# A change to a kernel

A Trainium2 kernel in raw Bass. Each change is traced through the code before it is run; then its result is given, and at the end why.

## The inputs

From the reference program:

~~~python
kernel_name = 'mk_lm_tower_d2_tok_ids768_r4_847d4d'
~~~

The reference program's inputs, by name, type and shape:

~~~text
x: int32 [64, 128]
itok_BS_0_255: int32 [64, 128]
mask_BS_i1_0: int32 [64, 128]
itok_BS_0_511: int32 [64, 128]
L0_tok_word_table: float32 [7500, 192]
L0_tok_demo_table: float32 [64, 192]
L0_tok_posi_table: float32 [128, 192]
L0_tok_seg_table: float32 [2, 192]
L0_tok_ln_gamma: float32 [192]
L0_tok_ln_beta: float32 [192]
L0_attn_Wqkv_w: float32 [576, 192]
L0_attn_Wqkv_b: float32 [576]
L0_attn_Wproj_w: float32 [192, 192]
L0_attn_Wproj_b: float32 [192]
L0_ffn_gate_w: float32 [192, 4]
L0_ffn_gate_b: float32 [4]
L0_ffn_gate_center: float32 [4]
L0_ffn_w1: float32 [4, 192, 768]
L0_ffn_b1: float32 [4, 768]
L0_ffn_w2: float32 [4, 768, 192]
L0_ffn_b2: float32 [4, 192]
L1_attn_W_in: float32 [768, 192]
L1_attn_conv_w: float32 [384, 4]
L1_attn_conv_b: float32 [384]
L1_attn_W_xproj: float32 [44, 384]
L1_attn_W_dt: float32 [384, 12]
L1_attn_b_dt: float32 [384]
L1_attn_A_log: float32 [384, 16]
L1_attn_D_param: float32 [384]
L1_attn_W_out: float32 [192, 384]
L1_ffn_router_w: float32 [192, 8]
L1_ffn_router_b: float32 [8]
L1_ffn_w1: float32 [8, 192, 768]
L1_ffn_b1: float32 [8, 768]
L1_ffn_w2: float32 [8, 768, 192]
L1_ffn_b2: float32 [8, 192]
~~~

## The kernel

This version passes the check below. Parts that the changes do not touch are left out, as marked.

~~~python
from contextlib import ExitStack
import concourse.bass as bass
from concourse import mybir
ALU = mybir.AluOpType
ACT = mybir.ActivationFunctionType
AX = mybir.AxisListType.X
F32 = mybir.dt.float32
BF16 = mybir.dt.bfloat16
I32 = mybir.dt.int32
U32 = mybir.dt.uint32
P = 128
B = 64
C = 192
CR = C - P
G = 4
NG = B // G
TOK = G * P
HEADS, HD = 12, 16
RG = 4
HC = HEADS // RG
HID = 768
HK = HID // P
E0, E1 = 4, 8
BIG = 1.0e10
class Phase(ExitStack):
    def __init__(self, nc):
        super().__init__()
        self.nc, self.sems = nc, []
# ... lines 29 to 34 stand in the diff
            starts = [n for n in nums if n - 1 not in nums]
            ends = [n + 1 for n in nums if n + 1 not in nums]
            with self.nc.Block() as block:
                @block.gpsimd
                def _(pool):
                    for a, b in zip(starts, ends):
                        pool.sem_clear(range(a, b))
        return super().__exit__(*exc)
def stand_alone(eng, go):
    eng.sem_inc(go, 1)
class LayerNorm:
    def __init__(self, nc, ctx, name, eps, K):
        self.nc, self.eps, self.const, self.go = nc, eps, K.mhalf, K.go
        sb = lambda n, s: ctx.enter_context(nc.sbuf_tensor(f"{name}_{n}", s, F32))
        sem = lambda n: ctx.sem(f"{name}_{n}")
# ... lines 50 to 55 left out
    def stats(self, dve, g, src):
        for j in range(G):
            dve.bn_stats(self.bn[:, j, :], src(j)).then_inc(self.bn_done, 1)
        for j in range(G):
            dve.wait_ge(self.bn_done, g * G + j + 1)
            stand_alone(dve, self.go)
            dve.bn_aggr(self.mv[:, j, :], self.bn[:, j, :]).then_inc(self.mv_done, 1)
    def rstd(self, pool, g):
        pool.wait_ge(self.mv_done, g * G + G)
        stand_alone(pool, self.go)
        pool.tensor_scalar(self.ve[:, :], self.mv[:, :, 1], self.eps, None, ALU.add).then_inc(self.eps_done, 1)
        pool.wait_ge(self.eps_done, g + 1)
        pool.tensor_tensor(self.rs[:, :], self.ve[:, :], self.const[:, 0:G], ALU.pow).then_inc(self.rs_done, 1)
    def normalise(self, dve, g, src, dst, done):
        dve.wait_ge(self.rs_done, g + 1)
        for j in range(G):
            dve.tensor_scalar(dst(j), src(j), self.mv[:, j, 0:1], self.rs[:, j:j + 1],
                              ALU.subtract, ALU.mult).then_inc(done, 1)
def constants(nc, ctx, A):
    sb = lambda n, s, dt=F32: ctx.enter_context(nc.sbuf_tensor(n, s, dt))
    sem = lambda n: ctx.sem(n)
    K = type("Constants", (), {})()
    K.ident = sb("ident", [P, P])
    K.identb = sb("identb", [P, P], BF16)
# ... lines 80 to 85 stand in the diff
        def _(pool):
            pool.memset(K.ident[:, :], 0.0).then_inc(zeroed, 1)
            pool.memset(K.identb[:, :], 0.0).then_inc(zeroed, 1)
            pool.memset(K.mhalf[:, :], -0.5)
            pool.memset(K.ones[:, :], 1.0)
            pool.wait_ge(zeroed, 2)
            for t in (K.ident, K.identb):
                pool.affine_select(out=t[:, :], in_=t[:, :], compare_op=ALU.not_equal, fill=1.0, base=0,
                                   pattern=[[-1, P]], channel_multiplier=1)
    return K
def attention_phase(nc, A, H, bank, K, X):
    with Phase(nc) as ctx:
        sb = lambda n, s, dt=F32: ctx.enter_context(nc.sbuf_tensor(n, s, dt))
        sem = lambda n: ctx.sem(n)
# ... lines 100 to 110 left out
        idx = sb("idx", [P, G], I32)
# ... lines 112 to 119 left out
        zTa, zTb = sb("zTa", [P, TOK]), sb("zTb", [CR + 1, TOK])
        V = [sb(f"V{i}", [P, G, HEADS, 32]) for i in range(2)]
        qT = [sb(f"qT{i}", [P, HC, TOK]) for i in range(2)]
        NE = 4
        mx = sb("mx", [P, NE, HC])
        S = sb("S", [P, NE, HC, P])
        ST = sb("ST", [P, NE, HC, P])
        OT = sb("OT", [P, 2, HC, P])
        ri = sb("ri", [P, 2, HEADS])
        at = sb("at", [P, 2, C])
        aTa, aTb = sb("aTa", [P, 2, P]), sb("aTb", [CR + 1, 2, P])
        ln_e = LayerNorm(nc, ctx, "ln_e", 1e-12, K)
        ln_a = LayerNorm(nc, ctx, "ln_a", 1e-5, K)
        CUTS = 12
# ... lines 134 to 140 stand in the diff
        s_qps, s_q = sem("qps_ready"), sem("q_ready")
        s_sc, s_mx, s_sub, s_exp = sem("scores_ready"), sem("max_ready"), sem("sub_ready"), sem("exp_ready")
        s_pT, s_pTc, s_pv = sem("probsT_ready"), sem("probsT_copied"), sem("pv_ready")
        s_OT, s_O, s_V = sem("heads_copied"), sem("heads_back"), sem("V_cleared")
        s_ri, s_at, s_aT, s_aTc = sem("rowsum_inv"), sem("att_ready"), sem("attT_ready"), sem("attT_copied")
        s_pr, s_out = sem("proj_ready"), sem("res_ready")
        OB = (5, 2)
# ... lines 148 to 152 left out
            def _(pool):
                pool.memset(wqp_a[:, :], 0.0).then_inc(cleared, 1)
                pool.memset(wqp_b[:, :], 0.0).then_inc(cleared, 1)
                pool.memset(mask[:, :, :], 0.0).then_inc(cleared, 1)
                pool.iota(col_i[:, :], pattern=[[0, 2]], base=0, channel_multiplier=1).then_inc(cleared, 1)
                pool.wait_ge(cleared, 4)
                pool.affine_select(out=mask[:, :, :], in_=mask[:, :, :], compare_op=ALU.is_ge,
                                   fill=-4.0 * BIG, base=0, pattern=[[0, HC], [-1, P]], channel_multiplier=1).then_inc(cleared, 1)
                pool.wait_ge(cleared, 5)
                pool.iota(col_i[64:128, 1:2], pattern=[[0, 1]], base=0, channel_multiplier=1).then_inc(cleared, 1)
                pool.wait_ge(cleared, 6)
                pool.tensor_copy(col[:, :], col_i[:, :])
            @block.vector
            def _(dve):
                for v in V:
                    dve.memset(v[:, :, :, :], 0.0).then_inc(s_V, 1)
                dve.wait_ge(s_V, 2)
                for v in V:
                    dve.memset(v[:, :, :, HD:HD + 1], 1.0)
                dve.memset(zeros[:, :], 0.0).then_inc(s_zeros, 1)
                dve.memset(mul3[:, :], 3.0).then_inc(mul3_set, 1)
                dve.memset(zTb[CR:CR + 1, :], 1.0)
                dve.memset(aTb[CR:CR + 1, :, :], 1.0)
                dve.wait_ge(mul3_set, 1)
                dve.memset(mul3[64:66, :], 1.0)
# ... lines 178 to 198 left out
        with nc.Block() as block:
# ... lines 200 to 214 left out
            first = lambda g: isinstance(g, int) and g == 0
            def ids_front(sp, g):
                if not isinstance(g, int) or g > 0:
                    sp.wait_ge(s_onehot, g * 2)
                sl = bass.ds(g * TOK, TOK)
# ... lines 220 to 223 left out
            def _(sp):
                ids_front(sp, 0)
                sp.wait_ge(s_zeros, 1)
                rows = X.rearrange("(q p r) c -> q p (r c)", q=CUTS, p=P)
                for q in range(CUTS):
                    sp.dma_start(rows[q, :, :], zeros[:, :]).then_inc(s_clr, 16)
                with sp.Fori(1, NG) as g:
                    ids_front(sp, g)
                sp.wait_ge(s_clr, 16 * CUTS)
# ... lines 233 to 252 left out
            def _(pool):
                pool_front(pool, 0)
                with pool.Fori(1, NG) as g:
                    pool_front(pool, g)
            def dve_front(dve, g):
                later = not isinstance(g, int) or g > 0
# ... lines 259 to 307 left out
            def dve_residual(dve, g, j):
# ... lines 309 to 312 left out
                hs = H[:, bass.ds(g * G + j, 1), :]
# ... lines 314 to 324 left out
            def _(dve):
                for step in dve_front(dve, 0).values():
                    step()
                every_group(dve, dve_body)
# ... lines 329 to 383 left out
            def _(act):
                act_keep(act, 0)
                act_zT(act, 0)
                for k in range(HC + 2):
                    act_q(act, 0, 0, k)
                every_group(act, act_body)
            def pe_embed(pe, g):
                later = not isinstance(g, int) or g > 0
# ... lines 392 to 394 left out
                for b in range(2):
                    for j in (2 * b, 2 * b + 1):
                        o = bank[:, 6 + b, (j % 2) * C:(j % 2 + 1) * C]
                        sl = slice(j * P, (j + 1) * P)
                        pe.matmul(o, oh_p[:, sl], posi_t[:, :], start=True, stop=False)
                        mm = pe.matmul(o, oh_d[:, sl], ds_t[:, :], start=False, stop=True)
                    mm.then_inc(s_embps, 1)
            def pe_zT(pe, g):
                pe.wait_ge(s_z, g * G + G)
                pe.wait_ge(s_emb, g * 2 + 2)
                for j in range(G):
                    mm = pe.transpose(bank[:, 6, j * P:(j + 1) * P], z[:, j, 0:P], K.ident[:, :])
                mm.then_inc(s_zTps, 1)
                for j in range(G):
                    mm = pe.transpose(bank[0:CR, 7, j * P:(j + 1) * P], z[:, j, P:C], K.ident[:, :])
                mm.then_inc(s_zTps, 1)
            def pe_q(pe, g, k):
# ... lines 412 to 419 left out
                else:
                    for j in (2 * (k - HC), 2 * (k - HC) + 1):
                        o = bank[:, 6 + k % 2, (j % 2) * C:(j % 2 + 1) * C]
                        sl = slice(j * P, (j + 1) * P)
                        pe.matmul(o, zTa[:, sl], wq_a[:, :], start=True, stop=False)
                        mm = pe.matmul(o, zTb[:, sl], wq_b[:, :], start=False, stop=True)
                    mm.then_inc(s_qps, 1)
            def pe_scores(pe, g, u, i):
# ... lines 428 to 434 left out
                for c in range(HC):
                    q = qT[i][32 * r:32 * r + HD, c, j * P:(j + 1) * P]
                    mm = pe.matmul(bank[:, u % 2, c * P:(c + 1) * P], q, q, start=False, stop=(c == HC - 1))
                mm.then_inc(s_sc, 1)
            def pe_probsT(pe, g, u):
# ... lines 440 to 443 left out
                for c in range(HC):
                    mm = pe.transpose(bank[:, 3 + u % 2, c * P:(c + 1) * P], S[:, u % NE, c, :], K.ident[:, :])
                mm.then_inc(s_pT, 1)
            def pe_pv(pe, g, u, i):
# ... lines 448 to 454 left out
                for c in range(HC):
                    h = RG * c + r
                    mm = pe.matmul(bank[32 * r:32 * r + 32, OB[j % 2], c * P:(c + 1) * P], V[i][:, j, h, :], ST[:, u % NE, c, :],
# ... lines 458 to 460 left out
            def pe_O(pe, g, j):
                pe.wait_ge(s_OT, g * G + j + 1)
                for c in range(HC):
                    mm = pe.transpose(bank[:, OB[j % 2], c * P:(c + 1) * P], OT[:, j % 2, c, :], K.ident[:, :])
                mm.then_inc(s_O, 1)
            def pe_aT(pe, g, j):
                pe.wait_ge(s_at, g * G + j + 1)
                pe.transpose(bank[:, OB[j % 2], 0:P], at[:, j % 2, 0:P], K.ident[:, :])
                pe.transpose(bank[0:CR, OB[j % 2], P:2 * P], at[:, j % 2, P:C], K.ident[:, :]).then_inc(s_aT, 1)
# ... lines 470 to 493 left out
            def _(pe):
                pe_embed(pe, 0)
                pe_zT(pe, 0)
# ... lines 497 to 509 stand in the diff
            sb2 = lambda n, s, dt=F32: c2.enter_context(nc.sbuf_tensor(f"{name}_{n}", s, dt))
            Z = sb2("Z", [P, B, C])
# ... lines 512 to 531 stand in the diff
                for dst, src in ((gw_a[:, :], A[name + "_gate"][0:P, :]), (gw_b[0:CR, :], A[name + "_gate"][P:C, :]),
                                 (gw_b[CR:CR + 1, :], A[name + "_gate_b"])):
# ... lines 534 to 599 stand in the diff
        sem = lambda n: ctx.sem(f"{name}q_{n}")
        tri = sb("tri", [P, P])
        irow = sb("irow", [P, 64], I32)
        row = sb("row", [P, 64])
        prio, lim, cen = sb("prio", [P, E]), sb("lim", [P, NJ]), sb("cen", [P, E])
        keep = sb("keep", [P, E, B])
        m = sb("m", [P, 2, B])
        pm = sb("pm", [P, B])
        oh = sb("oh", [P, 2, E, B])
# ... lines 609 to 618 left out
        s_dif, s_exp, s_all, s_rank, s_step = sem("margin_ready"), sem("exp_ready"), sem("choice_ready"), sem("ranks_ready"), sem("dve_step")
        def over_e(x):
            return x.rearrange("p e t -> p t e")
        with nc.Block() as block:
            @block.gpsimd
            def _(pool):
                pool.memset(tri[:, :], 1.0).then_inc(s_tri, 1)
                pool.iota(irow[:, :], pattern=[[1, 64]], base=0, channel_multiplier=0).then_inc(s_tri, 1)
                pool.wait_ge(s_tri, 2)
                pool.affine_select(out=tri[:, :], in_=tri[:, :], compare_op=ALU.is_gt, fill=0.0, base=0,
                                   pattern=[[1, P]], channel_multiplier=-1).then_inc(s_row, 1)
                pool.tensor_copy(row[:, :], irow[:, :]).then_inc(s_row, 1)
            if center:
                @block.sync
                def _(sp):
                    sp.dma_start(cen[:, :], A[center].partition_broadcast(P)).then_inc(s_cen, 16)
            @block.scalar
            def _(act):
                if top == 2:
                    act.wait_ge(s_dif, 1)
                    act.activation(ew[:, :], posf[:, :], ACT.Exp).then_inc(s_exp, 1)
            @block.tensor
            def _(pe):
                pe.wait_ge(s_all, 1)
                pe.wait_ge(s_row, 2)
                a = Aall[:, :, :].rearrange("p e t -> p (e t)")
                pe.matmul(bank[:, 0, 0:E * B], tri[:, :], a, start=True, stop=True)
                pe.matmul(bank[:, 1, 0:E * B], K.ones[:, :], a, start=True, stop=True).then_inc(s_rank, 1)
            @block.vector
            def _(dve):
# ... lines 649 to 694 left out
                step(dve.tensor_tensor_scan(tincl[:, :], one[:, :], tiles[:, :], 0.0, ALU.mult, ALU.add))
                step(dve.tensor_tensor(tbase[:, :], tincl[:, :], tiles[:, :], ALU.subtract))
                step(dve.scalar_tensor_tensor(pos[:, :, :], tbase[:, :].unsqueeze(2).to_broadcast([P, E, B]), float(TOK),
                                              pos[:, :, :], ALU.mult, ALU.add))
                for k in range(top):
                    step(dve.tensor_tensor(tmp[:, :, :], oh[:, k, :, :], pos[:, :, :], ALU.mult))
                    step(dve.reduce_sum(posf[:, :], over_e(tmp[:, :, :]), AX))
                    step(dve.tensor_copy(pos_i[:, k, :], posf[:, :]))
                step(dve.tensor_tensor(exc[:, :, :], row[0:1, 0:NT].unsqueeze(2).to_broadcast([1, NT, E]),
# ... lines 704 to 717 stand in the diff
            if not isinstance(i, int) or i > 0:
                pool.wait_ge(s_sc[b], i * n_dma)
            pool.tensor_copy(idx[b][:, :, :], pos_i[:, :, bass.ds(g * G, G)]).then_inc(s_idx, 1)
            pool.wait_ge(s_idx, g + 1)
            pool.wait_ge(s_st, g + 1)
            pool.sem_inc(s_alone, 1)
            for j in range(G):
                for k in range(top):
                    pool.indirect_dma_start(X, bass.IndirectOffsetOnAxis(idx[b][:, k, j:j + 1].bitcast(U32), 0),
                                            st[b][:, j, :], None).then_inc(s_sc[b], 16)
        s_alone = sem("stand_alone")
        with nc.Block() as block:
            @block.scalar
            def _(act):
                def pair(i):
                    for b in range(2):
                        if not isinstance(i, int) or i > 0:
                            act.wait_ge(s_sc[b], i * n_dma)
                            act.sem_inc(s_alone, 1)
                        act.copy(st[b][:, :, :], Z[:, bass.ds(i * (2 * G) + b * G, G), :]).then_inc(s_st, 1)
                pair(0)
                with act.Fori(1, NG // 2) as i:
                    pair(i)
            @block.gpsimd
            def _(pool):
                for b in range(2):
                    scatter(pool, 0, b)
                with pool.Fori(1, NG // 2) as i:
                    for b in range(2):
                        scatter(pool, i, b)
                for b in range(2):
                    pool.wait_ge(s_sc[b], NG // 2 * n_dma)
def expert_tiles(nc, name, A, bank, K, NT, ex_i, X, Y):
    with Phase(nc) as ctx:
        sb = lambda n, s, dt=F32: ctx.enter_context(nc.sbuf_tensor(f"{name}t_{n}", s, dt))
        sem = lambda n: ctx.sem(f"{name}t_{n}")
        two = range(2)
        w1a, w1b = [sb(f"w1a{b}", [P, HID]) for b in two], [sb(f"w1b{b}", [CR + 1, HID]) for b in two]
        w2, b2 = [sb(f"w2{b}", [P, HK, C]) for b in two], [sb(f"b2{b}", [P, C]) for b in two]
        x = [sb(f"x{b}", [P, G, C]) for b in two]
# ... lines 758 to 764 stand in the diff
        Yv = Y.rearrange("(s p j) c -> p s (j c)", p=P, j=G)
        W1, B1, W2, B2 = (A[f"{name}_{n}"] for n in ("w1", "b1", "w2", "b2"))
        YB = (5, 6)
        def tiles(step):
            step(0, 0)
            step(0, 1)
            yield 1, NT // 2
            if NT % 2:
                step(NT // 2, 0)
# ... lines 774 to 778 left out
        with nc.Block() as block:
            @block.sync
            def _(sp):
                def load(i, b):
                    s = i * 2 + b
                    e = sp.value_load(ex_i[0:1, bass.ds(s, 1)], min_val=0, max_val=A[f"{name}_w1"].shape[0] - 1)
                    if not isinstance(i, int) or i > 0:
                        sp.wait_ge(s_xTps, s * 2 - 2)
                    sp.dma_start(x[b][:, :, :].rearrange("p j c -> p (j c)"),
                                 Xv[:, bass.ds(s, 1), :].rearrange("p s n -> p (s n)")).then_inc(s_x[b], 16)
                    if not isinstance(i, int) or i > 0:
                        sp.wait_ge(s_y, (s - 1) * G)
                    sp.dma_start(w1a[b][:, :], W1[bass.ds(e, 1), 0:P, :].rearrange("a k n -> k (a n)")).then_inc(s_w[b], 16)
                    sp.dma_start(w1b[b][0:CR, :], W1[bass.ds(e, 1), P:C, :].rearrange("a k n -> k (a n)")).then_inc(s_w[b], 16)
                    sp.dma_start(w1b[b][CR:CR + 1, :], B1[bass.ds(e, 1), :]).then_inc(s_w[b], 16)
                    sp.dma_start(w2[b][:, :, :], W2[bass.ds(e, 1), :, :].rearrange("a (m p) c -> p (a m) c", p=P)).then_inc(s_w[b], 16)
# ... lines 795 to 797 left out
            def _(pool):
                def store(i, b):
                    s = i * 2 + b
                    pool.wait_ge(s_y, s * G + G)
                    pool.dma_start(Yv[:, bass.ds(s, 1), :].rearrange("p s n -> p (s n)"),
                                   y[b][:, :, :].rearrange("p j c -> p (j c)")).then_inc(s_yout[b], 16)
                run(pool, store)
                for b in two:
                    pool.wait_ge(s_yout[b], 16 * ((NT + 1 - b) // 2))
# ... lines 807 to 842 left out
            def _(act):
                def gelus(i, b):
                    s = i * 2 + b
                    if not isinstance(i, int) or i > 0:
                        act.wait_ge(s_yps, s * G - G)
                    for m in range(HK):
                        act.wait_ge(s_h, s * HK + m + 1)
                        act.activation(h[b][:, m, :], bank[:, 2 + m % 3, :], ACT.Gelu).then_inc(s_gelu, 1)
                run(act, gelus)
            @block.tensor
            def _(pe):
                def transposes(i, b):
                    s = i * 2 + b
                    pe.wait_ge(s_x[b], i * 16 + 16)
                    if not (isinstance(i, int) and i == 0 and b == 0):
                        pe.wait_ge(s_xT, s * 2)
                    for j in range(G):
                        mm = pe.transpose(bank[:, 0, j * P:(j + 1) * P], x[b][:, j, 0:P], K.ident[:, :])
                    mm.then_inc(s_xTps, 1)
                    for j in range(G):
                        mm = pe.transpose(bank[0:CR, 1, j * P:(j + 1) * P], x[b][:, j, P:C], K.ident[:, :])
                    mm.then_inc(s_xTps, 1)
                def first(i, b):
# ... lines 866 to 875 left out
                def second(i, b):
                    s = i * 2 + b
                    pe.wait_ge(s_gelu, s * HK + HK)
                    for j in range(G):
                        if j >= 2 or not (isinstance(i, int) and i == 0 and b == 0):
                            pe.wait_ge(s_y, s * G + j - 1)
                        for m in range(HK):
                            mm = pe.matmul(bank[:, YB[j % 2], 0:C], h[b][:, m, j * P:(j + 1) * P], w2[b][:, m, :],
                                           start=(m == 0), stop=(m == HK - 1))
                        mm.then_inc(s_yps, 1)
# ... lines 886 to 890 left out
                with pe.Fori(1, NT // 2) as i:
# ... lines 892 to 894 left out
                    first(i, 0)
                    transposes(i, 1)
                    second(i, 0)
                first(NT // 2 - 1, 1)
                if NT % 2:
                    transposes(NT // 2, 0)
                second(NT // 2 - 1, 1)
# ... lines 902 to 918 stand in the diff
                    g = i * 2 + b
                    if not isinstance(i, int) or i > 0:
                        pool.wait_ge(s_add, (g - 1) * adds)
                    pool.tensor_copy(idx[b][:, :, :], pos_i[:, :, bass.ds(g * G, G)]).then_inc(s_idx, 1)
                    pool.wait_ge(s_idx, g + 1)
                    pool.sem_inc(s_alone, 1)
                    for j in range(G):
                        for k in range(top):
                            pool.indirect_dma_start(yg[b][:, j, k, :], None, Y,
                                                    bass.IndirectOffsetOnAxis(idx[b][:, k, j:j + 1].bitcast(U32), 0)).then_inc(s_g[b], 16)
# ... lines 929 to 934 left out
            def _(dve):
                def add(i, b):
                    g = i * 2 + b
                    dve.wait_ge(s_g[b], i * n_dma + n_dma)
                    if top == 1:
                        hs = H[:, bass.ds(g * G, G), :]
                        dve.tensor_tensor(hs, hs, yg[b][:, :, 0, :], ALU.add).then_inc(s_add, 1)
                        return
                    for k in range(top):
                        for j in range(G):
                            hs = H[:, bass.ds(g * G + j, 1), :].rearrange("p a c -> p (a c)")
                            if k:
                                dve.wait_ge(s_add, g * adds + j + 1)
                            dve.scalar_tensor_tensor(hs, yg[b][:, j, k, :], wgt[:, k, bass.ds(g * G + j, 1)], hs,
                                                     ALU.mult, ALU.add).then_inc(s_add, 1)
                for b in range(2):
                    add(0, b)
# ... lines 952 to 958 stand in the diff
        two = range(2)
        DC, NS, TAPS, R = 3, 16, 4, 12
        BC = 2 * NS
        MID, LO, HI, DT = 0, BC, 2 * BC, 3 * BC
# ... lines 963 to 965 left out
        win_a, win_b = sb("win_a", [P, 2 * DC * P]), sb("win_b", [CR, 2 * DC * P])
        cw, cb = sb("cw", [P, DC, TAPS]), sb("cb", [P, DC])
        wx, wdt = sb("wx", [P, DC, DT + R]), sb("wdt", [DT + R, DC * P])
        bdt, Ac, Dp = sb("bdt", [P, DC]), sb("Ac", [P, DC, NS]), sb("Dp", [P, DC])
        wo = sb("wo", [P, DC, C])
        zTa, zTb = sb("zTa", [P, TOK]), sb("zTb", [CR, TOK])
        xp = sb("xp", [P, DC, G, PW])
# ... lines 973 to 978 stand in the diff
        parts = [sb(f"parts{d}", [DT, TOK], BF16) for d in two]
        r = sb("r", [P, DC, TOK])
        dt = [sb(f"dt{d}", [P, DC, TOK]) for d in two]
        u = [sb(f"u{d}", [P, DC, TOK]) for d in two]
        e, w1 = dt, u
        gz = sb("gz", [P, DC, TOK])
        ys = sb("ys", [P, DC, TOK])
        Bs = [sb(f"Bs{b}", [P, TOK]) for b in two]
        dA = [sb(f"dA{b}", [P, FL + 1]) for b in two]
        dBx = [sb(f"dBx{b}", [P, FL + 1]) for b in two]
        h = [sb(f"h{b}", [P, FL + 1]) for b in two]
        NPR = 4
        pr = [sb(f"pr{b}", [P, DC, TOK]) for b in range(NPR)]
        ln = LayerNorm(nc, ctx, "m_ln", 1e-5, K)
        loaded, cleared, s_Ac = sem("loaded"), sem("cleared"), sem("A_ready")
        s_z, s_zTps, s_zT = sem("z_ready"), sem("zTps_ready"), sem("zT_ready")
        s_xps, s_xp, s_zps, s_zc, s_gz = sem("xps_ready"), sem("xp_ready"), sem("zps_ready"), sem("z_copied"), sem("gate_ready")
        s_cvps, s_cv, s_xc, s_pjps, s_part = (sem(n) for n in ("convps_ready", "conv_ready", "xc_ready", "pjps_ready", "part_steps"))
        s_pdt, s_rem, s_lo = sem("pdt_ready"), sem("rem_ready"), sem("lo_ready")
# ... lines 998 to 1003 stand in the diff
        def data(t):
            return t[:, 0:FL].rearrange("p (c b t) -> p c b t", c=DC, b=G)[:, :, :, 1:L1]
        def seqs(t):
            return t[:, :, :].rearrange("p c (b t) -> p c b t", b=G)
        with nc.Block() as block:
            @block.sync
            def _(sp):
# ... lines 1011 to 1020 left out
                ):
                    sp.dma_start(dst, src).then_inc(loaded, 16)
            @block.scalar
            def _(act):
                act.wait_ge(loaded, 16 * 13)
                act.activation(Ac[:, :, :], Ac[:, :, :], ACT.Exp).then_inc(s_Ac, 1)
            @block.vector
            def _(dve):
                for b in two:
                    dve.memset(dA[b][:, :], 0.0)
                    dve.memset(dBx[b][:, :], 0.0)
                dve.memset(xp[:, :, :, :], 0.0)
                dve.wait_ge(loaded, 16 * 13)
                for c in range(DC):
                    for k in range(TAPS):
                        dve.tensor_scalar(dg[:, c, k, :], K.ident[:, :], cw[:, c, k:k + 1], None, ALU.mult)
                dve.wait_ge(s_Ac, 1)
                dve.tensor_scalar(Ac[:, :, :], Ac[:, :, :], -1.0, None, ALU.mult)
            @block.gpsimd
            def _(pool):
                pool.memset(E3[:, :], 0.0).then_inc(s_dg, 1)
                for i, o in enumerate((MID, LO, HI)):
                    pool.wait_ge(s_dg, i + 1)
                    pool.affine_select(out=E3[o:o + BC, :], in_=E3[o:o + BC, :], compare_op=ALU.not_equal, fill=1.0,
                                       base=0, pattern=[[-1, BC]], channel_multiplier=1).then_inc(s_dg, 1)
        def chain(g, d, norm=True, first=False):
            q = g * 2 + d
            static = isinstance(g, int)
            gl = g + d
            hh = lambda j: H[:, bass.ds(gl * G + j, 1), :].rearrange("p a c -> p (a c)")
            def pe_conv(pe, c):
# ... lines 1052 to 1059 left out
                for k in range(TAPS):
                    o = k if d == 0 else 2 * (TAPS - 1) - k
                    mm = pe.matmul(bank[:, 7 - c % 2, :], dg[:, c, k, :], xp[:, c, :, o:o + P], start=(k == 0), stop=(k == TAPS - 1))
# ... lines 1063 to 1075 left out
            def pe_proj(pe):
                pe.wait_ge(s_xc, q + 1)
                for c in range(DC):
                    mm = pe.matmul(bank[0:DT + R, 6, :], wx[:, c, :], xc[d][:, c, :], start=(c == 0), stop=(c == DC - 1))
# ... lines 1080 to 1115 left out
            def act_e(act):
# ... lines 1117 to 1122 left out
                act.activation(w1[d][:, :, :], e[d][:, :, :], ACT.Identity, bias=K.ones[:, 0:1]).then_inc(s_w1, 1)
# ... lines 1124 to 1127 left out
            def pool_er(pool):
                pool.wait_ge(s_e, q + 1)
                pool.tensor_tensor(r[:, :, :], r[:, :, :], e[d][:, :, :], ALU.add).then_inc(s_er, 1)
            def dve_dt(dve):
                dve.wait_ge(s_ln, q + 1)
                dve.scalar_tensor_tensor(w1[d][:, :, :], w1[d][:, :, :], -1.0, dt[d][:, :, :], ALU.add, ALU.subtract).then_inc(s_nc, 1)
                dve.wait_ge(s_nc, q + 1)
                dve.wait_ge(s_er, q + 1)
                dve.tensor_tensor(dt[d][:, :, :], r[:, :, :], w1[d][:, :, :], ALU.subtract).then_inc(s_sp, 1)
# ... lines 1137 to 1145 stand in the diff
                if not first:
                    pe.wait_ge(s_abs, (q + 1) * 2 * DC)
                for j in range(G):
                    mm = pe.transpose(bank[:, 6, j * P:(j + 1) * P], z[:, j, 0:P], K.ident[:, :])
                mm.then_inc(s_zTps, 1)
                for j in range(G):
                    mm = pe.transpose(bank[0:CR, 7, j * P:(j + 1) * P], z[:, j, P:C], K.ident[:, :])
                mm.then_inc(s_zTps, 1)
            def act_zT(act):
                if not first:
                    act.wait_ge(s_zps, gl * DC)
                act.wait_ge(s_zTps, gl * 2 + 1)
                act.copy(zTa[:, :], bank[:, 6, :]).then_inc(s_zT, 1)
                act.wait_ge(s_zTps, gl * 2 + 2)
                act.copy(zTb[:, :], bank[0:CR, 7, :]).then_inc(s_zT, 1)
            def pe_in(pe, c):
                s_ps, s_used = (s_xps, s_xp) if d == 0 else (s_zps, s_zc)
                if c == 0:
                    pe.wait_ge(s_zT, g * 2 + 2)
# ... lines 1165 to 1171 left out
                pe.matmul(o, win_b[:, m], zTb[:, :], start=False, stop=True).then_inc(s_ps, 1)
            def act_in(act, c):
                v = bank[:, 6 + c % 2, :]
                if d == 0:
# ... lines 1176 to 1178 left out
                    act.copy(xp[:, c, :, TAPS - 1:TAPS - 1 + P], v.rearrange("p (b t) -> p b t", b=G)).then_inc(s_xp, 1)
                else:
# ... lines 1181 to 1183 left out
                    act.copy(gz[:, c, :], v).then_inc(s_zc, 1)
            def pool_xs(pool):
                pool.wait_ge(s_xc, q + 1)
                if not static or g > 0:
                    pool.wait_ge(s_ops, g * 2)
                pool.tensor_tensor(ys[:, :, :], xc[0][:, :, :], xc[1][:, :, :], ALU.add).then_inc(s_xs, 1)
            W = {"pe": [], "act": [], "dve": [], "pool": []}
            def put(eng, unit, f, *a):
# ... lines 1192 to 1198 stand in the diff
            if d == 0:
                put("act", 0, act_zT)
            put("pe", 0, pe_in, 0); put("pe", 0, pe_in, 1)
            put("act", 2, act_in, 0); put("act", 2, act_in, 1)
            put("pe", 2, pe_in, 2); put("pe", 3, pe_conv, 0)
            put("act", 4, act_in, 2); put("act", 5, act_conv, 0)
            put("pe", 4, pe_conv, 1); put("pe", 5, pe_conv, 2)
            put("act", 6, act_conv, 1); put("act", 7, act_conv, 2); put("act", 7, act_xc)
# ... lines 1207 to 1249 left out
        def pe_sum(pe, g, d, n):
# ... lines 1251 to 1254 left out
            for c in range(DC):
                mm = pe.matmul(bank[:, c, :], K.ident[:, :], pr[n % NPR][:, c, :], start=(d == 0 and n == 0),
# ... lines 1257 to 1308 left out
        def pe_out(pe, g):
            pe.wait_ge(s_gy, g + 1)
            for j in range(G):
                for c in range(DC):
                    mm = pe.matmul(bank[:, j // 2, (j % 2) * C:(j % 2 + 1) * C], ys[:, c, j * P:(j + 1) * P],
# ... lines 1314 to 1316 left out
        def dve_out(dve, g):
            for b in two:
                dve.wait_ge(s_ops, g * 2 + b + 1)
                hs = H[:, bass.ds(g * G + 2 * b, 2), :]
# ... lines 1321 to 1375 left out
            def _(act):
                def main(act, g, d, n, end, prepare):
                    act_decay(act, g, d, n)
                    if not (end and n >= NS - 1):
                        act_B(act, *ahead(g, d, n, 1))
                    prepare()
                program(act, "act", main, lambda act: act_B(act, 0, 0, 0), nothing)
            @block.gpsimd
            def _(pool):
                def main(pool, g, d, n, end, prepare):
                    if n not in BY_DVE:
                        make_dBx(pool, g, d, n, s_dBx)
                    prepare()
                program(pool, "pool", main, nothing, nothing)
# ... lines 1390 to 1409 left out
def tower(nc, A, out, upto=4):
    with Phase(nc) as ctx:
        H = ctx.enter_context(nc.sbuf_tensor("H", [P, B, C], F32))
        bank = ctx.enter_context(nc.psum_tensor("bank", [P, 8, 512], F32))
        K = constants(nc, ctx, A)
        slots = (2 * B * P // TOK + E1 - 1) * TOK
        X = nc.dram_tensor("slots_x", (slots, C), F32).ap()
# ... lines 1417 to 1427 stand in the diff
            def _(sp):
                sp.dma_start(out.rearrange("(t p) c -> p t c", p=P), H[:, :, :]).then_inc(stored, 16)
                sp.wait_ge(stored, 16)
def layout(inputs):
# ... lines 1432 to 1457 left out
    A = {n: nc.dram_tensor(n, a.shape, mybir.dt.from_np(a.dtype), kind="ExternalInput").ap() for n, a in arrays.items()}
# ... lines 1459 to 1462 left out
~~~

## The check

Each version is built for the chip and then run in the instruction-level simulator with its race detector on. The run must end, and the outputs must be finite and agree with the reference within bounds. A version can fail by a data race, a semaphore race, a deadlock, NaN or inf, wrong values, a read of memory that it has not written, or a refusal by the build. The simulator fills memory that was never written with NaN and refuses most reads of bytes that still belong to an earlier tile.

## Change 1, to the kernel above

~~~diff
--- before.py
+++ after.py
@@ -29,6 +29,9 @@
     def sem(self, name):
         self.sems.append(self.enter_context(self.nc.semaphore(name)))
         return self.sems[-1]
+    def software(self, K, n):
+        self.sems += K.software[0:n]
+        return K.software[0:n]
     def __exit__(self, *exc):
         if exc[0] is None and self.sems:
             nums = sorted(s.num for s in self.sems)
@@ -80,6 +83,7 @@
     K.mhalf = sb("mhalf", [P, G])
     K.ones = sb("ones", [P, P])
     K.go = sem("stand_alone")
+    K.software = [sem(f"software_dma{b}") for b in range(2)]
     zeroed, made = sem("const_zeroed"), sem("const_made")
     with nc.Block() as block:
         @block.gpsimd
@@ -134,7 +138,7 @@
         zeros = sb("zeros", [P, X.shape[0] // (P * CUTS) * C])
         s_zeros, s_clr = sem("zeros_set"), sem("slots_cleared")
         loaded, cleared, mul3_set = sem("a_loaded"), sem("a_cleared"), sem("mul3_set")
-        s_ids, s_idx, s_word = sem("ids_in"), sem("idx_ready"), sem("word_in")
+        s_ids, s_idx, s_word = sem("ids_in"), sem("idx_ready"), *ctx.software(K, 1)
         s_onehot, s_embps, s_emb = sem("onehot_ready"), sem("embps_ready"), sem("emb_ready")
         s_xn, s_gam, s_h1, s_h1kept = sem("xn_ready"), sem("gamma_done"), sem("h1_ready"), sem("h1_kept")
         s_z, s_zTps, s_zT = sem("z_ready"), sem("zTps_ready"), sem("zT_ready")
@@ -497,13 +501,17 @@
                 for k in range(HC + 2):
                     pe_q(pe, 0, k)
                 every_group(pe, pe_body)
-def expert_phase(nc, name, A, H, bank, K, E, top, center, X, Y):
-    NT = top * B * P // TOK + E - 1
+def expert_tiles_of(E, top):
+    return top * B * P // TOK + E - 1
+def expert_phase(nc, name, A, H, bank, K, E, top, center, X, Y, pos_i=None, out=None):
+    NT = expert_tiles_of(E, top)
     NJ = B * P // TOK
     with Phase(nc) as ctx:
         sb = lambda n, s, dt=F32: ctx.enter_context(nc.sbuf_tensor(f"{name}_{n}", s, dt))
         sem = lambda n: ctx.sem(f"{name}_{n}")
-        pos_i = sb("pos_i", [P, top, B], I32)
+        fetch = pos_i is None
+        if fetch:
+            pos_i = sb("pos_i", [P, top, B], I32)
         wgt = sb("wgt", [P, top, B])
         ex_i = sb("ex_i", [1, NT], I32)
         with Phase(nc) as c2:
@@ -512,20 +520,31 @@
             L = sb2("L", [P, E, B])
             router_pass(nc, name, A, H, bank, K, E, Z, L)
             routing(nc, name, A, bank, K, E, top, center, NT, NJ, L, pos_i, wgt, ex_i)
-            scatter_rows(nc, name, top, Z, pos_i, X)
+            scatter_rows(nc, name, K, top, Z, pos_i, X)
         X, Y = X[0:NT * TOK, :], Y[0:NT * TOK, :]
         expert_tiles(nc, name, A, bank, K, NT, ex_i, X, Y)
-        combine(nc, name, H, top, pos_i, wgt, Y)
+        if fetch:
+            combine(nc, name, K, H, top, pos_i, wgt, Y, out)
 def router_pass(nc, name, A, H, bank, K, E, Z, L):
     with Phase(nc) as ctx:
         sb = lambda n, s, dt=F32: ctx.enter_context(nc.sbuf_tensor(f"{name}r_{n}", s, dt))
         sem = lambda n: ctx.sem(f"{name}r_{n}")
+        two = range(2)
         gw_a, gw_b = sb("gw_a", [P, E]), sb("gw_b", [CR + 1, E])
-        z = sb("z", [P, G, C])
-        zTa, zTb = sb("zTa", [P, TOK]), sb("zTb", [CR + 1, TOK])
-        ln = LayerNorm(nc, ctx, name + "_ln", 1e-5, K)
+        z = [sb(f"z{b}", [P, G, C]) for b in two]
+        zTa, zTb = [sb(f"zTa{b}", [P, TOK]) for b in two], [sb(f"zTb{b}", [CR + 1, TOK]) for b in two]
+        lgT = [sb(f"lgT{b}", [E, TOK]) for b in two]
+        ln = [LayerNorm(nc, ctx, f"{name}_ln{b}", 1e-5, K) for b in two]
         loaded, ones = sem("loaded"), sem("ones")
         s_z, s_kept, s_zTps, s_zT, s_lg, s_L = (sem(n) for n in ("z_ready", "z_kept", "zTps_ready", "zT_ready", "logits_ready", "logits_kept"))
+        s_lT = sem("logitsT_ready")
+        s_lTc = sem("logitsT_copied")
+        PAIRS = NG // 2
+        def pairs(eng, body):
+            body(0, True, False)
+            with eng.Fori(1, PAIRS - 1) as i:
+                body(i, False, False)
+            body(PAIRS - 1, False, True)
         with nc.Block() as block:
             @block.sync
             def _(sp):
@@ -534,66 +553,102 @@
                     sp.dma_start(dst, src).then_inc(loaded, 16)
             @block.gpsimd
             def _(pool):
-                ln.rstd(pool, 0)
-                with pool.Fori(1, NG) as g:
-                    ln.rstd(pool, g)
-            def dve_step(dve, g):
-                later = not isinstance(g, int) or g > 0
-                h = lambda j: H[:, bass.ds(g * G + j, 1), :].rearrange("p a c -> p (a c)")
-                ln.stats(dve, g, h)
-                if later:
-                    dve.wait_ge(s_zTps, g * 2)
-                    dve.wait_ge(s_kept, g)
-                ln.normalise(dve, g, h, lambda j: z[:, j, :], s_z)
+                def body(i, first, last):
+                    for b in two:
+                        ln[b].rstd(pool, i)
+                pairs(pool, body)
             @block.vector
             def _(dve):
-                dve.memset(zTb[CR:CR + 1, :], 1.0).then_inc(ones, 1)
-                dve_step(dve, 0)
-                with dve.Fori(1, NG) as g:
-                    dve_step(dve, g)
-            def act_step(act, g):
-                act.wait_ge(s_z, g * G + G)
-                act.copy(Z[:, bass.ds(g * G, G), :], z[:, :, :]).then_inc(s_kept, 1)
-                if not isinstance(g, int) or g > 0:
-                    act.wait_ge(s_lg, g)
-                act.wait_ge(s_zTps, g * 2 + 1)
-                act.copy(zTa[:, :], bank[:, 0, :]).then_inc(s_zT, 1)
-                act.wait_ge(s_zTps, g * 2 + 2)
-                act.copy(zTb[0:CR, :], bank[0:CR, 1, :]).then_inc(s_zT, 1)
-                act.wait_ge(s_lg, g + 1)
-                act.copy(L[:, :, bass.ds(g * G, G)], bank[:, 2, 0:G * E].rearrange("p (j e) -> p e j", j=G)).then_inc(s_L, 1)
+                def rows(i, b):
+                    return lambda j: H[:, bass.ds((i * 2 + b) * G + j, 1), :].rearrange("p a c -> p (a c)")
+                def norm(i, b, first):
+                    g = i * 2 + b
+                    if not first:
+                        dve.wait_ge(s_zTps, (g - 1) * 2)
+                        dve.wait_ge(s_kept, g - 1)
+                    ln[b].normalise(dve, i, rows(i, b), lambda j: z[b][:, j, :], s_z)
+                def body(i, first, last):
+                    ln[1].stats(dve, i, rows(i, 1))
+                    norm(i, 0, first)
+                    if not last:
+                        ln[0].stats(dve, i + 1, rows(i + 1, 0))
+                    norm(i, 1, first)
+                for b in two:
+                    dve.memset(zTb[b][CR:CR + 1, :], 1.0).then_inc(ones, 1)
+                ln[0].stats(dve, 0, rows(0, 0))
+                pairs(dve, body)
             @block.scalar
             def _(act):
-                act_step(act, 0)
-                with act.Fori(1, NG) as g:
-                    act_step(act, g)
-            def pe_step(pe, g):
-                later = not isinstance(g, int) or g > 0
-                pe.wait_ge(s_z, g * G + G)
-                if later:
-                    pe.wait_ge(s_zT, g * 2)
-                for j in range(G):
-                    mm = pe.transpose(bank[:, 0, j * P:(j + 1) * P], z[:, j, 0:P], K.ident[:, :])
-                mm.then_inc(s_zTps, 1)
-                for j in range(G):
-                    mm = pe.transpose(bank[0:CR, 1, j * P:(j + 1) * P], z[:, j, P:C], K.ident[:, :])
-                mm.then_inc(s_zTps, 1)
-                pe.wait_ge(s_zT, g * 2 + 2)
-                if later:
-                    pe.wait_ge(s_L, g)
-                for j in range(G):
-                    sl = slice(j * P, (j + 1) * P)
-                    o = bank[:, 2, j * E:(j + 1) * E]
-                    pe.matmul(o, zTa[:, sl], gw_a[:, :], start=True, stop=False)
-                    mm = pe.matmul(o, zTb[:, sl], gw_b[:, :], start=False, stop=True)
-                mm.then_inc(s_lg, 1)
+                def zT(i, b, first):
+                    g = i * 2 + b
+                    act.wait_ge(s_z, g * G + G)
+                    act.copy(Z[:, bass.ds(g * G, G), :], z[b][:, :, :]).then_inc(s_kept, 1)
+                    if not first:
+                        act.wait_ge(s_lT, g - 1)
+                    act.wait_ge(s_zTps, g * 2 + 1)
+                    act.copy(zTa[b][:, :], bank[:, 3 * b, :]).then_inc(s_zT, 1)
+                    act.wait_ge(s_zTps, g * 2 + 2)
+                    act.copy(zTb[b][0:CR, :], bank[0:CR, 3 * b + 1, :]).then_inc(s_zT, 1)
+                def lT(i, b):
+                    act.wait_ge(s_lT, i * 2 + b + 1)
+                    act.copy(lgT[b][:, :], bank[0:E, 3 * b + 2, :]).then_inc(s_lTc, 1)
+                def keep(i, b):
+                    g = i * 2 + b
+                    act.wait_ge(s_lg, g + 1)
+                    act.copy(L[:, :, bass.ds(g * G, G)], bank[:, 3 * b + 2, 0:G * E].rearrange("p (j e) -> p e j", j=G)).then_inc(s_L, 1)
+                def body(i, first, last):
+                    zT(i, 0, first)
+                    if not first:
+                        lT(i - 1, 1)
+                        keep(i - 1, 0)
+                    zT(i, 1, first)
+                    lT(i, 0)
+                    if not first:
+                        keep(i - 1, 1)
+                pairs(act, body)
+                lT(PAIRS - 1, 1)
+                for b in two:
+                    keep(PAIRS - 1, b)
             @block.tensor
             def _(pe):
+                def transposes(i, b, first):
+                    g = i * 2 + b
+                    pe.wait_ge(s_z, g * G + G)
+                    if not first:
+                        pe.wait_ge(s_zT, (g - 1) * 2)
+                    for j in range(G):
+                        mm = pe.transpose(bank[:, 3 * b, j * P:(j + 1) * P], z[b][:, j, 0:P], K.ident[:, :])
+                    mm.then_inc(s_zTps, 1)
+                    for j in range(G):
+                        mm = pe.transpose(bank[0:CR, 3 * b + 1, j * P:(j + 1) * P], z[b][:, j, P:C], K.ident[:, :])
+                    mm.then_inc(s_zTps, 1)
+                def logits(i, b, first):
+                    g = i * 2 + b
+                    pe.wait_ge(s_zT, g * 2 + 2)
+                    if not first:
+                        pe.wait_ge(s_L, g - 1)
+                    pe.matmul(bank[0:E, 3 * b + 2, :], gw_a[:, :], zTa[b][:, :], start=True, stop=False)
+                    pe.matmul(bank[0:E, 3 * b + 2, :], gw_b[:, :], zTb[b][:, :], start=False, stop=True).then_inc(s_lT, 1)
+                def back(i, b):
+                    pe.wait_ge(s_lTc, i * 2 + b + 1)
+                    stand_alone(pe, K.go)
+                    for j in range(G):
+                        mm = pe.transpose(bank[:, 3 * b + 2, j * E:(j + 1) * E], lgT[b][:, j * P:(j + 1) * P], K.ident[0:E, 0:E])
+                    mm.then_inc(s_lg, 1)
+                def body(i, first, last):
+                    transposes(i, 1, first)
+                    if not first:
+                        back(i - 1, 1)
+                    logits(i, 0, first)
+                    if not last:
+                        transposes(i + 1, 0, False)
+                    back(i, 0)
+                    logits(i, 1, first)
                 pe.wait_ge(loaded, 48)
-                pe.wait_ge(ones, 1)
-                pe_step(pe, 0)
-                with pe.Fori(1, NG) as g:
-                    pe_step(pe, g)
+                pe.wait_ge(ones, 2)
+                transposes(0, 0, True)
+                pairs(pe, body)
+                back(PAIRS - 1, 1)
 def routing(nc, name, A, bank, K, E, top, center, NT, NJ, L, pos_i, wgt, ex_i):
     with Phase(nc) as ctx:
         sb = lambda n, s, dt=F32: ctx.enter_context(nc.sbuf_tensor(f"{name}q_{n}", s, dt))
@@ -704,14 +759,14 @@
                                        tincl[0:1, :].unsqueeze(1).to_broadcast([1, NT, E]), ALU.is_ge))
                 step(dve.reduce_sum(exf[:, :], exc[:, :, :], AX))
                 step(dve.tensor_scalar(ex_i[:, :], exf[:, :], float(E - 1), None, ALU.min))
-def scatter_rows(nc, name, top, Z, pos_i, X):
+def scatter_rows(nc, name, K, top, Z, pos_i, X):
     with Phase(nc) as ctx:
         sb = lambda n, s, dt=F32: ctx.enter_context(nc.sbuf_tensor(f"{name}s_{n}", s, dt))
         sem = lambda n: ctx.sem(f"{name}s_{n}")
         st = [sb(f"st{b}", [P, G, C]) for b in range(2)]
         idx = [sb(f"idx{b}", [P, top, G], I32) for b in range(2)]
         s_st, s_idx = sem("staged"), sem("idx_ready")
-        s_sc = [sem(f"scattered{b}") for b in range(2)]
+        s_sc = ctx.software(K, 2)
         n_dma = 16 * top * G
         def scatter(pool, i, b):
             g = i * 2 + b
@@ -758,7 +813,8 @@
         y = [sb(f"y{b}", [P, G, C]) for b in two]
         xTa, xTb = [sb(f"xTa{b}", [P, TOK]) for b in two], [sb(f"xTb{b}", [CR + 1, TOK]) for b in two]
         h = [sb(f"h{b}", [P, HK, TOK]) for b in two]
-        s_w, s_x, s_yout = ([sem(f"{n}{b}") for b in two] for n in ("w_in", "x_in", "y_stored"))
+        s_w, s_x = ([sem(f"{n}{b}") for b in two] for n in ("w_in", "x_in"))
+        s_yout = ctx.software(K, 2)
         s_ones, s_xTps, s_xT, s_h, s_gelu, s_yps, s_y = (
             sem(n) for n in ("ones", "xTps_ready", "xT_ready", "hidden_ready", "gelu_ready", "yps_ready", "y_ready"))
         Xv = X.rearrange("(s p j) c -> p s (j c)", p=P, j=G)
@@ -902,17 +958,26 @@
                 if NT % 2:
                     first(NT // 2, 0)
                     second(NT // 2, 0)
-def combine(nc, name, H, top, pos_i, wgt, Y):
+def combine(nc, name, K, H, top, pos_i, wgt, Y, out):
     with Phase(nc) as ctx:
         sb = lambda n, s, dt=F32: ctx.enter_context(nc.sbuf_tensor(f"{name}c_{n}", s, dt))
         sem = lambda n: ctx.sem(f"{name}c_{n}")
         yg = [sb(f"yg{b}", [P, G, top, C]) for b in range(2)]
         idx = [sb(f"idx{b}", [P, top, G], I32) for b in range(2)]
         s_idx, s_add, s_alone = sem("idx_ready"), sem("added"), sem("stand_alone")
-        s_g = [sem(f"gathered{b}") for b in range(2)]
+        s_g = ctx.software(K, 2)
         n_dma = 16 * top * G
         adds = 1 if top == 1 else top * G
+        stored = sem("stored")
+        rows = out.rearrange("(t p) c -> p t c", p=P)
         with nc.Block() as block:
+            @block.sync
+            def _(sp):
+                with sp.Fori(0, NG) as g:
+                    sp.wait_ge(s_add, g * adds + adds)
+                    part = bass.ds(g * G, G)
+                    sp.dma_start(rows[:, part, :], H[:, part, :]).then_inc(stored, 16)
+                sp.wait_ge(stored, 16 * NG)
             @block.gpsimd
             def _(pool):
                 def gather(i, b):
@@ -952,7 +1017,7 @@
                 with dve.Fori(1, NG // 2) as i:
                     for b in range(2):
                         add(i, b)
-def mamba_phase(nc, A, H, bank, K):
+def mamba_phase(nc, A, H, bank, K, pos_i, Y):
     with Phase(nc) as ctx:
         sb = lambda n, s, dt=F32: ctx.enter_context(nc.sbuf_tensor(f"m_{n}", s, dt))
         sem = lambda n: ctx.sem(f"m_{n}")
@@ -973,6 +1038,7 @@
         dg = sb("dg", [P, DC, TAPS, P])
         E3 = sb("E3", [DT, BC], BF16)
         z = sb("z", [P, G, C])
+        idx = sb("idx", [P, G], I32)
         xc = [sb(f"xc{d}", [P, DC, TOK]) for d in two]
         pdt = sb("pdt", [DT + R, TOK])
         rem = pdt[0:HI, :]
@@ -998,6 +1064,7 @@
         s_dtps, s_abs, s_e, s_w1, s_ln, s_nc, s_sp = (sem(n) for n in ("dtps_ready", "abs_ready", "e_ready", "e1_ready", "ln_ready", "corr_ready", "dt_ready"))
         s_er, s_dBv, s_dg = sem("r_plus_e_ready"), sem("dBx_by_dve"), sem("E3_steps")
         s_u, s_xs = sem("u_ready"), sem("xs_ready")
+        s_idx, s_got, s_added = sem("idx_ready"), *ctx.software(K, 1), sem("rows_added")
         s_Bps, s_B, s_Cps, s_dA, s_dBx, s_h, s_pr, s_red = (
             sem(n) for n in ("Bps_ready", "B_ready", "Cps_ready", "dA_ready", "dBx_ready", "h_ready", "readout_ready", "summed"))
         s_ys, s_gy, s_ops, s_out = sem("y_ready"), sem("gated_ready"), sem("outps_ready"), sem("res_ready")
@@ -1137,9 +1204,24 @@
             def dve_u(dve):
                 dve.wait_ge(s_sp, q + 1)
                 dve.tensor_tensor(u[d][:, :, :], dt[d][:, :, :], xc[d][:, :, :], ALU.mult).then_inc(s_u, 1)
+            def pool_rows(pool):
+                if not first:
+                    pool.wait_ge(s_zTps, gl * 2)
+                pool.tensor_copy(idx[:, :], pos_i[:, 0, bass.ds(gl * G, G)]).then_inc(s_idx, 1)
+                pool.wait_ge(s_idx, gl + 1)
+                stand_alone(pool, K.go)
+                for j in range(G):
+                    pool.indirect_dma_start(z[:, j, :], None, Y,
+                                            bass.IndirectOffsetOnAxis(idx[:, j:j + 1].bitcast(U32), 0)).then_inc(s_got, 16)
+            def dve_rows(dve):
+                hs = H[:, bass.ds(gl * G, G), :]
+                dve.wait_ge(s_got, (gl + 1) * 16 * G)
+                dve.tensor_tensor(hs, hs, z[:, :, :], ALU.add).then_inc(s_added, 1)
+            def dve_stats(dve):
+                dve.wait_ge(s_added, gl + 1)
+                stand_alone(dve, K.go)
+                ln.stats(dve, gl, hh)
             def dve_norm(dve):
-                if not first:
-                    dve.wait_ge(s_zTps, gl * 2)
                 ln.normalise(dve, gl, hh, lambda j: z[:, j, :], s_z)
             def pe_zT(pe):
                 pe.wait_ge(s_z, gl * G + G)
@@ -1192,7 +1274,9 @@
                 W[eng].append((unit, f, a))
             if norm and (d == 1 or first):
                 at = -8 if first else 8
-                put("dve", at, lambda dve: ln.stats(dve, gl, hh))
+                put("pool", -10 if first else 1, pool_rows)
+                put("dve", at - 1, dve_rows)
+                put("dve", at, dve_stats)
                 put("pool", at + 1, lambda pool: ln.rstd(pool, gl))
                 put("dve", at + 2, dve_norm)
                 put("pe", at + 6, pe_zT)
@@ -1417,11 +1501,13 @@
         Y = nc.dram_tensor("slots_y", (slots, C), F32).ap()
         attention_phase(nc, A, H, bank, K, X)
         if upto > 1:
-            expert_phase(nc, "f0", A, H, bank, K, E0, 1, "f0_center", X, Y)
-        if upto > 2:
-            mamba_phase(nc, A, H, bank, K)
+            with Phase(nc) as c2:
+                pos_i = c2.enter_context(nc.sbuf_tensor("f0_pos_i", [P, 1, B], I32))
+                expert_phase(nc, "f0", A, H, bank, K, E0, 1, "f0_center", X, Y, pos_i)
+                mamba_phase(nc, A, H, bank, K, pos_i, Y[0:expert_tiles_of(E0, 1) * TOK, :])
         if upto > 3:
-            expert_phase(nc, "f1", A, H, bank, K, E1, 2, None, X, Y)
+            expert_phase(nc, "f1", A, H, bank, K, E1, 2, None, X, Y, None, out)
+            return
         stored = ctx.sem("out_stored")
         with nc.Block() as block:
             @block.sync
~~~

### Trace

1. Hunks in order.
- `Phase.software`: lends `K.software` semaphores to a phase, which clears them on exit.
- `constants`: two such semaphores.
- Attention: `s_word` becomes software 0.
- `expert_phase`: `pos_i` may come from outside, and `combine` is skipped for f0.
- `router_pass`: `z`, `zTa`, `zTb`, `lgT`, `ln` double. Banks are 0-2 and 3-5. Logits are made as [E, 512], then transposed back. New `s_lT`, `s_lTc`.
- `scatter_rows`, `expert_tiles`, `combine`: borrowed semaphores. `combine` also stores `out` per group from SP.
- `mamba_phase`: gathers Y rows into `z`, adds them to H, then takes stats. New `idx`, `s_idx`, `s_got`, `s_added`.
- `tower`: holds f0's `pos_i` over two phases and returns early.

2. Can a borrowed semaphore start nonzero or be cleared too early? `nums` includes it, so each borrowing phase ends with `pool.sem_clear` in its own Block. The borrowers run one after another: attention 0, f0 scatter 0-1, f0 tiles 0-1, mamba 0, f1 scatter, tiles, combine. None is nested in another borrower, and the middle phases create only their own semaphores. Scatter and tiles end with Pool waiting for full totals. Combine's and mamba's DVE waits take each group's full total before their Blocks end. `K.software` was entered in the tower's context, so no inner exit frees it. The starred assignments unpack to three names each.

3. Router DVE. Order: stats(0,0); body 0: stats ln1(0), norm g0, stats ln0(1), norm g1; body 1: stats ln1(1), norm g2, and so on.
- `z[b]` reuse at g=2 waits `s_zTps >= 2` and `s_kept >= 1`: group 0 transposed and copied. At g=3 it waits 4 and 2, and at g=15 28 and 14, which is group 13. Correct.
- Is `mv` of ln0 overwritten while Pool reads it? norm(i,0) waited `rs_done >= i+1`, and Pool's read of `mv` precedes that increment.
- Is `rs` overwritten under a normalise? Pool waits for `mv_done` of trip i+1, raised by DVE after normalise i in its strict FIFO.
- `s_z` rises by four per group in group order.

4. Router PE and ACT by hand.
- PE: T0; T1, L0, T2, B0, L1; T3, B1, L2, T4, B2, L3; ...; T15, B13, L14, B14, L15; B15.
- ACT: Z0, Z1, C0; Z2, C1, K0, Z3, C2, K1; ...; Z14, C13, K12, Z15, C14, K13; C15, K14, K15.
- T2 waits `s_zT >= 2`, from Z0. B0 waits `s_lTc >= 1`, from C0, which needs only L0. L1 waits `s_zT >= 4`, from Z1.
- Z2 waits `s_lT >= 1` and `s_zTps >= 5`: L0 and T2 come before B0 on PE. C1 needs L1, K0 needs B0.
- Z3 needs T3, B1 needs C1. L2 waits `s_zT >= 6` and `s_L >= 1`, from K0. L3 waits `s_L >= 2`, from K1, which needs B1.
- The last trip shifts by 12: L15 waits `s_L >= 14`, given by K13, which needs B13. B15 waits 16, from C15. No cycle.

5. Router buffers and banks.
- Bank 3b+2 is written by L(g), read by C(g), written by B(g) after `s_lTc`, read by K(g) after `s_lg`, and reused by L(g+2) after `s_L >= g+1`.
- `lgT[b]` is rewritten by C(g). C2 follows K0, which waited B0. C3 follows K1 (end of body 1), which waited B1. C15 follows K13. Closed.
- `zTa[b]` is rewritten only after `s_lT >= g-1`, which is L(g-2).
- Banks 3b and 3b+1 are reused after `s_zT >= (g-1)*2`.
- ACT and PE therefore never share an unordered bank.

6. Router operands. `gw_a` [128,E] against `zTa` [128,512] gives [E,512], one full bank. `gw_b` [65,E] against `zTb` [65,512] adds the bias through the ones row, set by two memsets and awaited by `ones, 2`. The back transpose takes [E,128] with the E by E identity into [128,E]. Four of them fill columns 0:4E, at most 32. Does each transpose's bit clearing lose anything? In the Trainium skill's page on PSUM, `first_mm` clears bits and not data, and nothing accumulates there afterwards. `keep` reads "(j e)", matching `j*E`.

7. f0 `pos_i` is [128,1,64] and routing writes `[:, k, :]` with k=0. It outlives mamba through `c2`. With top 1 the old combine added rows unweighted, so dropping `wgt` is right. NT is 16+3=19, and mamba's Y slice has 19*512 rows, all stored and awaited through `s_yout` before that Block ends.

8. Mamba gather. First: gl=0, no wait needed. For gl=1: `s_zTps >= 2`, so group 0's z is transposed, and idx's old DMAs have landed because DVE waited `s_got >= 64` before that z was normalised. Copy idx, `s_idx >= 2`, four gathers of 16. DVE waits 128, and at gl=15 1024. Can the count be met by other DMAs? Group gl+1's gathers need `s_zTps` of group gl, which comes after this wait, so no.

9. The removed `s_zTps` wait in `dve_norm`: is z still safe? Pool took the same wait before gathering, and DVE waited for those gathers. `dve_rows` reads z, raises `s_added`, and `dve_stats` waits for it before reading H; normalise follows. H group gl is touched only by DVE in the printed lines, and the residual for that group comes later.

10. Placement. Pool at -10 or 1, DVE rows at -9 or 7, stats at -8 or 8, rstd one later. The old append order already put 14 before 0, so the lists must be arranged by unit. The code consuming -10 and -9 is left out, as is the final chain's `norm` flag. Printed dependencies run Pool 1, DVE 7, DVE 8, Pool 9, DVE 10, PE 14, without a loop.

11. Mamba space. H 49152, K 1296, `pr` 24576, `dA`/`dBx`/`h` 37176, `xc`/`dt`/`u` 36864, `r`/`gz`/`ys` 18432, `dg` 6144, `xp` about 6432, and the rest about 27 KB give roughly 207.2 KB decimal against about 212,800 bytes. The growth is 256+16 bytes. Some declarations are left out, so the exact total cannot be formed; the visible room is over 5000 bytes.

12. Combine store. SP at g waits `s_add >= 8g+8`. DVE raises eight per group in order, and later adds touch other groups. The final wait is 16*16=256. The row mapping equals the old store, and only f1 reaches it with `out`. The early `return` still runs the tower's exit.

13. No printed line yields a fault. The riskiest new access is the gather into `z`, closed by `pool.wait_ge(s_zTps, gl * 2)` together with `dve.wait_ge(s_got, (gl + 1) * 16 * G)`. The remaining doubt is how unseen code handles unit -10. The forecast is a pass.

Verdict before the run: it passes the check (chance of passing: 86 in 100).

### Result

The version failed with a semaphore race.

~~~text
SemaphoreRace: Pool (I-4074) drains, which waits for semaphore $101 software_dma0 to reach 1536, the software DGE's count for the DMAs it queued on it, but the semaphore is at 512 after being decremented or cleared without a dma_reset: on hardware Pool is still waiting (dma_reset the semaphore before clearing it).
~~~

## Trying a fix

The message says that Pool's drain needs `software_dma0` at 1536 while it stands at 512. Attention queues 64 gathers on software 0, likely one per column of `idx` in each group: 64*16 = 1024. Its exit, through `self.sems += K.software[0:n]`, runs `sem_clear`. The f0 scatter then queues 8 groups of 64, which is 512. The semaphore reads 512, but the software DGE's count was not reset and reads 1024+512 = 1536. Lending one semaphore again after a clear set this off. The same slip follows in tiles, mamba and all of f1. A repair must keep each semaphore in step with its count. Handing every borrower its own semaphore, held by the tower and cleared only at its end, does so for all and leaves every wait starting from zero. Borrowers take 1+2+2+1+2+2+2 = 12.

~~~diff
--- before.py
+++ after.py
@@ -31,6 +31,5 @@
         return self.sems[-1]
     def software(self, K, n):
-        self.sems += K.software[0:n]
-        return K.software[0:n]
+        return [K.software.pop(0) for _ in range(n)]
     def __exit__(self, *exc):
         if exc[0] is None and self.sems:
@@ -84,5 +83,5 @@
     K.ones = sb("ones", [P, P])
     K.go = sem("stand_alone")
-    K.software = [sem(f"software_dma{b}") for b in range(2)]
+    K.software = [sem(f"software_dma{b}") for b in range(12)]
     zeroed, made = sem("const_zeroed"), sem("const_made")
     with nc.Block() as block:
~~~

Each of the twelve semaphores now serves one phase, starts at zero and is not cleared before the tower ends, so the semaphore and the software DGE's count agree at every Pool drain before the tower's own clear. No wait value changes. Ten more semaphores are held throughout, and by the printed lists they fit. The risks are a limit on software DMA semaphores that is not printed, and a second fault in mamba or the final store that the early stop hid. Chance of passing: 77 in 100.

The patched version passed the check.

The patched version passes, so the race is gone and no second fault shows; it was not run on a chip. It cures the fault and gives up reuse of two fixed semaphores: ten more stay held to the tower's exit. The message also names a `dma_reset` before the clear, which would go in `Phase.__exit__`; no run tested it. Attention's 64 gathers were inferred from left-out lines, though the remainder of 1024 agrees. That they fit by the printed lists also rests partly on left-out declarations.

## Why change 1 failed

The rule comes from the message: the software DGE keeps its own count of what it queued on a semaphore, a plain `sem_clear` leaves that count standing, and here, with more DMAs queued on it after the clear, Pool's drain waits for it. The Trainium skill's DMA page asks for a dedicated semaphore that is 0 at first DMA use. Before the change each phase created its own. By the message Pool would still be waiting on hardware; no chip run shows it.

The trace in hindsight. Step 2 went wrong. It asked whether a borrowed semaphore could start nonzero or be cleared too early, and took "each borrowing phase ends with `pool.sem_clear` in its own Block" as a full reset. The semaphore's value is not the only state.

The printed code showed the pattern: `return K.software[0:n]` hands software 0 to seven uses and software 1 to five, with a `sem_clear` and no `dma_reset` in the printed code between them. Adding the increments across phases, instead of within one, would have exposed the mismatch.

The old code created `s_word`, `scattered{b}` and the others anew in the phase that used them. What happened to their counts on release is not printed, but it passed. The patched version also gives each use its own semaphore, but holds all of them to the tower's exit.

The router recounts in steps 3 to 5 and the mamba waits in step 8 hold. Step 13's "No printed line yields a fault" was false. Its remaining doubt, unit -10, played no part in this failure.

To carry over. When a semaphore of Pool-issued DMAs is used again, within a phase or across phases, check that no clear or decrement without a `dma_reset` falls between uses, by comparing the total queued on its number since the kernel's start or the last `dma_reset` with the value at each later drain.
